# A change to a kernel

A Trainium2 kernel in raw Bass. Each change is traced through the code before it is run; then its result is given, and at the end why.

## The kernel

This version passes the check below.

~~~python
import numpy as np
import concourse.bass as bass
from concourse import mybir
from contextlib import ExitStack
F32, BF16, I32 = mybir.dt.float32, mybir.dt.bfloat16, mybir.dt.int32
ACT, ALU = mybir.ActivationFunctionType, mybir.AluOpType
BATCH, FIELDS, DIM = 2048, 39, 16
OUT = 128
DENSE, HID1, HID2 = 16, 512, 256
P = 128
TILE = 128
SUPER = 256
CHUNK = 32
COLS = CHUNK * DIM
N_SUPER = BATCH // SUPER
CHUNKS = SUPER // CHUNK
TILE_CHUNKS = TILE // CHUNK
PARTS = 3
ROWS = PARTS * FIELDS
SHIFTS = FIELDS // 2 + 1
GROUPS = -(-SHIFTS // PARTS)
LAST_ROWS = (SHIFTS - PARTS * (GROUPS - 1)) * FIELDS
SUBS = COLS // P
SUB_SAMPLES = P // DIM
MOMENTS = FIELDS + 1
TURN = DIM // 2
Z_BUFS = 4
SPLIT_AT, TURN_AT = 2, (2, 3)
GATHERED = FIELDS * 16
CONST_COLS = (GROUPS + 1) * ROWS
def group_rows(g):
    return ROWS if g < GROUPS - 1 else LAST_ROWS
def tower(nc, dense_t, ids, tables, pair_w, w1, w_top1a, w_top1b, b_top1, w_top2, b_top2, w_top3,
          select_const, ident_const, mask_const, out):
    ctx = ExitStack()
    with ctx:
        def sb(name, shape, dt=F32):
            return ctx.enter_context(nc.sbuf_tensor(name, shape, dt))
        def sem(name):
            return ctx.enter_context(nc.semaphore(name))
        pair_raw = sb("pair_raw", [ROWS, GROUPS, 2, OUT])
        w0_sb = sb("w0_sb", [ROWS, GROUPS, OUT])
        w1_sb = sb("w1_sb", [OUT, FIELDS, OUT])
        top1a_sb = sb("top1a_sb", [P, 2, HID1])
        top1b_sb = sb("top1b_sb", [DENSE, HID1])
        top2_sb = sb("top2_sb", [P, HID1 // P, HID2])
        top3_sb = sb("top3_sb", [P, HID2 // P])
        bias1_sb = sb("bias1_sb", [P, HID1 // P])
        bias2_sb = sb("bias2_sb", [P, HID2 // P])
        dense_sb = sb("dense_sb", [DENSE, BATCH])
        select_raw = sb("select_raw", [ROWS, CONST_COLS])
        select_sb = sb("select_sb", [ROWS, CONST_COLS], BF16)
        ident_raw = sb("ident_raw", [P, P])
        ident_sb = sb("ident_sb", [P, P], BF16)
        mask_sb = sb("mask_sb", [P, SUB_SAMPLES])
        idx_sb = sb("idx_sb", [P, 2, FIELDS], I32)
        emb = sb("emb", [P, 2, FIELDS * DIM])
        rest = sb("rest", [P, FIELDS * DIM])
        parts = sb("parts", [P, PARTS, FIELDS * DIM], BF16)
        cols = sb("cols", [ROWS, 2, TILE * DIM], BF16)
        base = sb("base", [ROWS, 2, COLS])
        pairs = sb("pairs", [ROWS, Z_BUFS, COLS])
        x1_sb = sb("x1_sb", [P, 2, SUBS * OUT])
        diag = sb("diag", [P, 2, SUBS, SUB_SAMPLES, MOMENTS])
        moments = sb("moments", [OUT, MOMENTS, SUPER])
        res_sb = sb("res_sb", [P, 2, SUPER])
        hid1_sb = sb("hid1_sb", [P, HID1 // P, SUPER])
        hid2_sb = sb("hid2_sb", [P, HID2 // P, SUPER])
        y_sb = sb("y_sb", [1, SUPER])
        shift_ps = [ctx.enter_context(nc.psum_tensor(f"shift_ps{i}", [P, COLS], F32)) for i in range(2)]
        x1_ps = [ctx.enter_context(nc.psum_tensor(f"x1_ps{i}", [P, SUBS * OUT], F32)) for i in range(2)]
        mom_ps = [ctx.enter_context(nc.psum_tensor(f"mom_ps{i}", [P, 512], F32)) for i in range(2)]
        misc_ps = ctx.enter_context(nc.psum_tensor("misc_ps", [P, 512], F32))
        top_ps = ctx.enter_context(nc.psum_tensor("top_ps", [P, 2, SUPER], F32))
        turn_ps = misc_ps[:, :].bitcast(BF16).rearrange("p (d b) -> p d b", b=TILE)
        MOM = SUB_SAMPLES * MOMENTS
        idx_loaded = [sem(f"idx_loaded{t}") for t in range(2)]
        gathered = [sem(f"gathered{t}") for t in range(2)]
        sel_loaded, pair_loaded, w1_loaded, top_loaded = (
            sem("sel_loaded"), sem("pair_loaded"), sem("w1_loaded"), sem("top_loaded"))
        const_ready, ones_ready, w0_ready = sem("const_ready"), sem("ones_ready"), sem("w0_ready")
        high_done, rest_done, middle_done, split_done = (
            sem("high_done"), sem("rest_done"), sem("middle_done"), sem("split_done"))
        turned, cols_done = sem("turned"), sem("cols_done")
        base_sel, base_done = sem("base_sel"), sem("base_done")
        shift_sel, pairs_done, pairs_used = sem("shift_sel"), sem("pairs_done"), sem("pairs_used")
        x1_done = sem("x1_done")
        diag_sel, diag_done = sem("diag_sel"), sem("diag_done")
        mom_sum, mom_done = sem("mom_sum"), sem("mom_done")
        cin2_sum, res_done = sem("cin2_sum"), sem("res_done")
        hid1_sum, hid1_done = sem("hid1_sum"), sem("hid1_done")
        hid2_sum, hid2_done = sem("hid2_sum"), sem("hid2_done")
        y_sum, y_done, y_stored = sem("y_sum"), sem("y_done"), sem("y_stored")
        def at_least(eng, semaphore, value):
            if not isinstance(value, int) or value > 0:
                eng.wait_ge(semaphore, value)
        def over_superblocks(eng, one):
            one(0)
            with eng.Fori(1, N_SUPER - 1) as sb_i:
                one(sb_i)
            one(N_SUPER - 1)
        def is_last(s):
            return isinstance(s, int) and s == N_SUPER - 1
        block = ctx.enter_context(nc.Block())
        @block.sync
        def _(sp):
            def load_indices(s, t):
                sp.dma_start(idx_sb[:, t, :], ids[bass.ds((2 * s + t) * TILE, TILE), :]).then_inc(
                    idx_loaded[t], 16)
            load_indices(0, 0)
            sp.dma_start(select_raw[:, :], select_const).then_inc(sel_loaded, 16)
            sp.dma_start(ident_raw[:, :], ident_const).then_inc(sel_loaded, 16)
            sp.dma_start(mask_sb[:, :], mask_const).then_inc(sel_loaded, 16)
            load_indices(0, 1)
            sp.dma_start(pair_raw[:, :, :, :], pair_w).then_inc(pair_loaded, 16)
            sp.dma_start(w1_sb[:, :, :], w1).then_inc(w1_loaded, 16)
            for dst, src in ((top1a_sb, w_top1a), (top1b_sb, w_top1b), (top2_sb, w_top2),
                             (top3_sb, w_top3), (bias1_sb, b_top1), (bias2_sb, b_top2),
                             (dense_sb, dense_t)):
                sp.dma_start(dst.ap(), src).then_inc(top_loaded, 16)
            def store_y(s):
                at_least(sp, y_done, s + 1)
                sp.dma_start(out[bass.ds(s * SUPER, SUPER), :].rearrange("b o -> o b"),
                             y_sb[:, :]).then_inc(y_stored, 16)
            def superblock(s):
                if not is_last(s):
                    for t in range(2):
                        at_least(sp, gathered[t], GATHERED * (s + 1))
                        load_indices(s + 1, t)
                if not (isinstance(s, int) and s == 0):
                    store_y(s - 1)
            over_superblocks(sp, superblock)
            store_y(N_SUPER - 1)
            sp.wait_ge(y_stored, 16 * N_SUPER)
        @block.gpsimd
        def _(pool):
            nc.gpsimd.memset(diag[:, 0], 0.0).then_inc(ones_ready, 1)
            nc.gpsimd.memset(diag[:, 1], 0.0).then_inc(ones_ready, 1)
            def superblock(s):
                for t in range(2):
                    for f in range(FIELDS):
                        pool.indirect_dma_start(
                            out=emb[:, t, f * DIM:(f + 1) * DIM], out_offset=None, in_=tables[f],
                            in_offset=bass.IndirectOffsetOnAxis(ap=idx_sb[:, t, f:f + 1], axis=0),
                        ).then_inc(gathered[t], 16)
                if not is_last(s):
                    pool.wait_ge(idx_loaded[0], 16 * (s + 2))
                    pool.wait_ge(idx_loaded[1], 16 * (s + 2))
                    pool.wait_ge(rest_done, 2 * (s + 1))
            pool.wait_ge(idx_loaded[0], 16)
            pool.wait_ge(idx_loaded[1], 16)
            over_superblocks(pool, superblock)
        @block.scalar
        def _(act):
            act.wait_ge(sel_loaded, 48)
            nc.scalar.copy(select_sb[:, :], select_raw[:, :]).then_inc(const_ready, 1)
            nc.scalar.copy(ident_sb[:, :], ident_raw[:, :]).then_inc(const_ready, 1)
            def high_part(s, t):
                act.wait_ge(gathered[t], GATHERED * (s + 1))
                at_least(act, turned, 2 * (2 * s + t))
                nc.scalar.copy(parts[:, 0, :], emb[:, t, :]).then_inc(high_done, 1)
            def middle_part(s, t):
                act.wait_ge(rest_done, 2 * s + t + 1)
                nc.scalar.copy(parts[:, 1, :], rest[:, :]).then_inc(middle_done, 1)
            def store_cols(s, t, half):
                act.wait_ge(turned, 2 * (2 * s + t) + half + 1)
                dst = cols[:, t, :].rearrange("p (b d) -> p b d", d=DIM)[:, :, half * TURN:(half + 1) * TURN]
                nc.scalar.copy(dst, turn_ps[:ROWS].rearrange("p d b -> p b d")).then_inc(cols_done, 1)
            def store_base(c, k):
                act.wait_ge(base_sel, c + 1)
                at_least(act, pairs_done, GROUPS * (c - 1))
                nc.scalar.copy(base[:, k % 2, :], misc_ps[:ROWS, :]).then_inc(base_done, 1)
            def store_x1(c, k):
                act.wait_ge(pairs_used, GROUPS * (c + 1))
                at_least(act, mom_sum, SUBS * (c - 1))
                nc.scalar.copy(x1_sb[:, k % 2, :], x1_ps[k % 2][:, :]).then_inc(x1_done, 1)
            def store_moments(c, k, j):
                act.wait_ge(mom_sum, SUBS * c + j + 1)
                first = (k * SUBS + j) * SUB_SAMPLES
                nc.scalar.copy(moments[:, :, first:first + SUB_SAMPLES],
                               mom_ps[j % 2][:, :MOM].rearrange("p (b m) -> p m b", m=MOMENTS)).then_inc(mom_done, 1)
            def store_results(s):
                act.wait_ge(cin2_sum, s + 1)
                act.wait_ge(mom_done, SUBS * CHUNKS * (s + 1))
                nc.scalar.copy(res_sb[:, 0, :], moments[:, FIELDS, :]).then_inc(res_done, 1)
                nc.scalar.copy(res_sb[:, 1, :], top_ps[:, 0, :]).then_inc(res_done, 1)
            def hidden1(s, half):
                act.wait_ge(hid1_sum, 2 * s + half + 1)
                for j in range(2):
                    o = 2 * half + j
                    nc.scalar.activation(hid1_sb[:, o, :], top_ps[:, j, :], ACT.Relu,
                                         bias=bias1_sb[:, o:o + 1]).then_inc(hid1_done, 1)
            def hidden2(s):
                act.wait_ge(hid2_sum, s + 1)
                for j in range(HID2 // P):
                    nc.scalar.activation(hid2_sb[:, j, :], top_ps[:, j, :], ACT.Relu,
                                         bias=bias2_sb[:, j:j + 1]).then_inc(hid2_done, 1)
            def store_result(s):
                act.wait_ge(y_sum, s + 1)
                at_least(act, y_stored, 16 * s)
                nc.scalar.copy(y_sb[:, :], top_ps[0:1, 0, :]).then_inc(y_done, 1)
            TOP_STEPS = [store_results, lambda s: hidden1(s, 0), lambda s: hidden1(s, 1), hidden2, store_result]
            def superblock(s):
                first = isinstance(s, int) and s == 0
                for k in range(CHUNKS):
                    c = CHUNKS * s + k
                    before = not (first and k == 0)
                    after = not (is_last(s) and k == CHUNKS - 1)
                    split = k % TILE_CHUNKS == SPLIT_AT and not (is_last(s) and k // TILE_CHUNKS)
                    turn = k % TILE_CHUNKS in TURN_AT and not (is_last(s) and k // TILE_CHUNKS)
                    t = (k // TILE_CHUNKS + 1) % 2
                    s_t = s if t else s + 1
                    k1 = (k - 1) % CHUNKS
                    if before:
                        store_x1(c - 1, k1)
                        store_moments(c - 1, k1, 0)
                    if turn and k % TILE_CHUNKS == TURN_AT[1]:
                        store_cols(s_t, t, 1)
                    if after:
                        store_base(c + 1, k + 1)
                    if split:
                        high_part(s_t, t)
                    if before:
                        store_moments(c - 1, k1, 1)
                    if split:
                        middle_part(s_t, t)
                    if before:
                        store_moments(c - 1, k1, 2)
                        store_moments(c - 1, k1, 3)
                    if turn and k % TILE_CHUNKS == TURN_AT[0]:
                        store_cols(s_t, t, 0)
                    if not first and k < len(TOP_STEPS):
                        TOP_STEPS[k](s - 1)
            high_part(0, 0)
            middle_part(0, 0)
            store_cols(0, 0, 0)
            store_cols(0, 0, 1)
            store_base(0, 0)
            act.wait_ge(top_loaded, 7 * 16)
            over_superblocks(act, superblock)
            c = N_SUPER * CHUNKS - 1
            store_x1(c, CHUNKS - 1)
            for j in range(SUBS):
                store_moments(c, CHUNKS - 1, j)
            for step in TOP_STEPS:
                step(N_SUPER - 1)
        @block.vector
        def _(dve):
            def rest_part(s, t):
                dve.wait_ge(high_done, 2 * s + t + 1)
                nc.vector.tensor_tensor(rest[:, :], emb[:, t, :], parts[:, 0, :], ALU.subtract).then_inc(rest_done, 1)
            def low_part(s, t):
                dve.wait_ge(middle_done, 2 * s + t + 1)
                nc.vector.tensor_tensor(parts[:, 2, :], rest[:, :], parts[:, 1, :], ALU.subtract).then_inc(split_done, 1)
            def multiply(c, k, g):
                n, nk = GROUPS * c + g, GROUPS * k + g
                if g == 0:
                    dve.wait_ge(base_done, c + 1)
                dve.wait_ge(shift_sel, n + 1)
                at_least(dve, pairs_used, n + 1 - Z_BUFS)
                r = group_rows(g)
                nc.vector.tensor_tensor(pairs[:r, nk % Z_BUFS, :], base[:r, k % 2, :], shift_ps[nk % 2][:r, :],
                                        ALU.mult).then_inc(pairs_done, 1)
            def fill_diagonal(c, k):
                dve.wait_ge(diag_sel, c + 1)
                at_least(dve, mom_sum, SUBS * (c - 1))
                fields = misc_ps[:, :SUBS * FIELDS].rearrange("p (j m) -> p j m", m=FIELDS)
                shape = [P, SUBS, SUB_SAMPLES, FIELDS]
                nc.vector.tensor_tensor(
                    diag[:, k % 2, :, :, 0:FIELDS], fields.unsqueeze(2).to_broadcast(shape),
                    mask_sb[:, :].unsqueeze(1).unsqueeze(3).to_broadcast(shape), ALU.mult,
                ).then_inc(diag_done, 1)
            dve.wait_ge(ones_ready, 2)
            dve.wait_ge(sel_loaded, 48)
            for b in range(2):
                nc.vector.tensor_copy(diag[:, b, :, :, FIELDS],
                                      mask_sb[:, :].unsqueeze(1).to_broadcast([P, SUBS, SUB_SAMPLES])).then_inc(ones_ready, 1)
            dve.wait_ge(pair_loaded, 16)
            nc.vector.tensor_tensor(w0_sb[:, :, :], pair_raw[:, :, 0, :], pair_raw[:, :, 1, :], ALU.add).then_inc(w0_ready, 1)
            rest_part(0, 0)
            low_part(0, 0)
            def superblock(s):
                for k in range(CHUNKS):
                    c = CHUNKS * s + k
                    split = k % TILE_CHUNKS == SPLIT_AT and not (is_last(s) and k // TILE_CHUNKS)
                    t = (k // TILE_CHUNKS + 1) % 2
                    s_t = s if t else s + 1
                    for g in range(GROUPS):
                        multiply(c, k, g)
                        if split and g == 3:
                            rest_part(s_t, t)
                        if split and g == 5:
                            low_part(s_t, t)
                    fill_diagonal(c, k)
            over_superblocks(dve, superblock)
        @block.tensor
        def _(pe):
            mm = nc.tensor.matmul
            def turn(s, t, half):
                pe.wait_ge(split_done, 2 * s + t + 1)
                by_dim = parts[:, :, :].rearrange("p a (m d) -> p d (a m)", d=DIM)
                for i in range(TURN):
                    last = nc.tensor.transpose(turn_ps[:ROWS, i, :], by_dim[:, half * TURN + i, :], ident_sb[:, :])
                last.then_inc(turned, 1)
            def column_range(k):
                first = k % TILE_CHUNKS * COLS
                return cols[:, k // TILE_CHUNKS % 2, first:first + COLS]
            def select_base(c, k):
                mm(misc_ps[:ROWS, :], select_sb[:, GROUPS * ROWS:], column_range(k),
                   start=True, stop=True).then_inc(base_sel, 1)
            def select_shift(k, g):
                r = group_rows(g)
                mm(shift_ps[(GROUPS * k + g) % 2][:r, :], select_sb[:, g * ROWS:g * ROWS + r], column_range(k),
                   start=True, stop=True).then_inc(shift_sel, 1)
            def select_diagonal(k):
                for j in range(SUBS):
                    last = mm(misc_ps[:, j * FIELDS:(j + 1) * FIELDS], column_range(k)[:, j * P:(j + 1) * P],
                              select_sb[:, GROUPS * ROWS:GROUPS * ROWS + FIELDS], start=True, stop=True)
                last.then_inc(diag_sel, 1)
            def cin1(c, k, g):
                r = group_rows(g)
                if g == 0:
                    at_least(pe, x1_done, c - 1)
                for j in range(SUBS):
                    last = mm(x1_ps[k % 2][:, j * OUT:(j + 1) * OUT],
                              pairs[:r, (GROUPS * k + g) % Z_BUFS, j * P:(j + 1) * P], w0_sb[:r, g, :],
                              start=(g == 0 and j == 0), stop=(g == GROUPS - 1), skip_group_check=True)
                last.then_inc(pairs_used, 1)
            def sum_moments(c, k, j):
                if j == 0:
                    pe.wait_ge(x1_done, c + 1)
                    pe.wait_ge(diag_done, c + 1)
                at_least(pe, mom_done, SUBS * c + j - 1)
                mm(mom_ps[j % 2][:, :MOM], x1_sb[:, k % 2, j * OUT:(j + 1) * OUT], diag[:, k % 2, j, :, :],
                   start=True, stop=True).then_inc(mom_sum, 1)
            def cin2(s):
                pe.wait_ge(mom_done, SUBS * CHUNKS * (s + 1))
                at_least(pe, y_done, s)
                for m in range(FIELDS):
                    last = mm(top_ps[:, 0, :], w1_sb[:, m, :], moments[:, m, :], start=(m == 0), stop=(m == FIELDS - 1))
                last.then_inc(cin2_sum, 1)
            def hidden1(s, half):
                if half:
                    pe.wait_ge(hid1_done, 4 * s + 2)
                else:
                    pe.wait_ge(res_done, 2 * (s + 1))
                for j in range(2):
                    o = (2 * half + j) * P
                    for i in range(2):
                        mm(top_ps[:, j, :], top1a_sb[:, i, o:o + P], res_sb[:, i, :], start=(i == 0), stop=False)
                    last = mm(top_ps[:, j, :], top1b_sb[:, o:o + P], dense_sb[:, bass.ds(s * SUPER, SUPER)],
                              start=False, stop=True)
                last.then_inc(hid1_sum, 1)
            def hidden2(s):
                pe.wait_ge(hid1_done, 4 * (s + 1))
                for j in range(HID2 // P):
                    for i in range(HID1 // P):
                        last = mm(top_ps[:, j, :], top2_sb[:, i, j * P:(j + 1) * P], hid1_sb[:, i, :],
                                  start=(i == 0), stop=(i == HID1 // P - 1))
                last.then_inc(hid2_sum, 1)
            def result(s):
                pe.wait_ge(hid2_done, 2 * (s + 1))
                for i in range(HID2 // P):
                    last = mm(top_ps[0:1, 0, :], top3_sb[:, i:i + 1], hid2_sb[:, i, :],
                              start=(i == 0), stop=(i == HID2 // P - 1))
                last.then_inc(y_sum, 1)
            TOP_STEPS = [cin2, lambda s: hidden1(s, 0), lambda s: hidden1(s, 1), hidden2, result]
            pe.wait_ge(const_ready, 2)
            turn(0, 0, 0)
            pe.wait_ge(cols_done, 1)
            turn(0, 0, 1)
            pe.wait_ge(cols_done, 2)
            select_base(0, 0)
            select_shift(0, 0)
            select_shift(0, 1)
            pe.wait_ge(w0_ready, 1)
            pe.wait_ge(ones_ready, 4)
            pe.wait_ge(w1_loaded, 16)
            pe.wait_ge(top_loaded, 7 * 16)
            def superblock(s):
                first = isinstance(s, int) and s == 0
                for k in range(CHUNKS):
                    c = CHUNKS * s + k
                    before = not (first and k == 0)
                    after = not (is_last(s) and k == CHUNKS - 1)
                    turning = k % TILE_CHUNKS in TURN_AT and not (is_last(s) and k // TILE_CHUNKS)
                    t = (k // TILE_CHUNKS + 1) % 2
                    s_t = s if t else s + 1
                    for g in range(GROUPS):
                        pe.wait_ge(pairs_done, GROUPS * c + g + 1)
                        ahead = GROUPS * k + g + 2
                        if after or g + 2 < GROUPS:
                            select_shift(ahead // GROUPS, ahead % GROUPS)
                        cin1(c, k, g)
                        if g == 1 and turning and k % TILE_CHUNKS == TURN_AT[1]:
                            pe.wait_ge(diag_done, c)
                            pe.wait_ge(cols_done, 2 * (2 * s_t + t) + 1)
                            turn(s_t, t, 1)
                        if g == 2 and after:
                            at_least(pe, diag_done, c)
                            pe.wait_ge(cols_done, 2 * (2 * s + (k + 1) // TILE_CHUNKS + 1))
                            select_base(c + 1, k + 1)
                        if 1 <= g <= SUBS and before:
                            sum_moments(c - 1, (k - 1) % CHUNKS, g - 1)
                        if g == 4:
                            pe.wait_ge(base_done, c + (2 if after else 1))
                            select_diagonal(k)
                        if g == GROUPS - 1 and turning and k % TILE_CHUNKS == TURN_AT[0]:
                            pe.wait_ge(diag_done, c + 1)
                            turn(s_t, t, 0)
                    if not first and k < len(TOP_STEPS):
                        TOP_STEPS[k](s - 1)
            over_superblocks(pe, superblock)
            c = N_SUPER * CHUNKS - 1
            for j in range(SUBS):
                sum_moments(c, CHUNKS - 1, j)
            for step in TOP_STEPS:
                step(N_SUPER - 1)
def select_constant():
    part_field = np.arange(ROWS) % FIELDS
    blocks = []
    for g in range(GROUPS + 1):
        shift, m = np.divmod(np.arange(ROWS), FIELDS)
        wanted = (m + PARTS * g + shift) % FIELDS if g < GROUPS else m
        blocks.append(part_field[:, None] == wanted[None, :])
    return np.concatenate(blocks, axis=1).astype(np.float32)
def pair_rows():
    shift, m = np.divmod(np.arange(ROWS), FIELDS)
    s = shift[:, None] + PARTS * np.arange(GROUPS)[None, :]
    n = (m[:, None] + s) % FIELDS
    return m[:, None] * FIELDS + n, n * FIELDS + m[:, None], s
def kernel(**inputs):
    import concourse.bacc as bacc
    from concourse.bass_utils import run_bass_kernel_spmd
    a = {k: np.ascontiguousarray(v) for k, v in inputs.items()}
    w0, rows = a["L0_rec_W0"], pair_rows()
    pair_w = np.stack([w0[rows[0]], w0[rows[1]]], axis=2)
    pair_w[rows[2] == 0, 1] = 0
    pair_w[rows[2] >= SHIFTS] = 0
    arrays = {
        "dense_t": a["dense_ctx"].T,
        "ids": a["ids"],
        **{f"tbl_{f}": a[f"tbl_{f}"] for f in range(FIELDS)},
        "pair_w": pair_w,
        "w1": a["L0_rec_W1"].reshape(FIELDS, OUT, OUT).transpose(1, 0, 2),
        "w_top1a": a["W_top1"][:2 * P].reshape(2, P, HID1).transpose(1, 0, 2),
        "w_top1b": a["W_top1"][2 * P:],
        "b_top1": a["b_top1"].reshape(HID1 // P, P).T,
        "w_top2": a["W_top2"].reshape(HID1 // P, P, HID2).transpose(1, 0, 2),
        "b_top2": a["b_top2"].reshape(HID2 // P, P).T,
        "w_top3": a["W_top3"][:, 0].reshape(HID2 // P, P).T,
        "select_const": select_constant(),
        "ident_const": np.eye(P, dtype=np.float32),
        "mask_const": (np.arange(P)[:, None] // DIM == np.arange(SUB_SAMPLES)).astype(np.float32),
    }
    arrays = {f"in_{k}": np.ascontiguousarray(v) for k, v in arrays.items()}
    nc = bacc.Bacc("TRN2", target_bir_lowering=False, num_devices=1)
    ap = {k[3:]: nc.dram_tensor(k, v.shape, mybir.dt.from_np(v.dtype), kind="ExternalInput").ap()
          for k, v in arrays.items()}
    out = nc.dram_tensor("out_y", (BATCH, 1), F32, kind="ExternalOutput").ap()
    tower(nc, ap["dense_t"], ap["ids"], [ap[f"tbl_{f}"] for f in range(FIELDS)], ap["pair_w"], ap["w1"],
          ap["w_top1a"], ap["w_top1b"], ap["b_top1"], ap["w_top2"], ap["b_top2"], ap["w_top3"],
          ap["select_const"], ap["ident_const"], ap["mask_const"], out)
    r = run_bass_kernel_spmd(nc, [arrays], core_ids=[0])
    return r.results[0]["out_y"]
~~~

## The check

Each version is built for the chip and then run in the instruction-level simulator with its race detector on. The run must end, and the outputs must be finite and agree with the reference within bounds. A version can fail by a data race, a semaphore race, a deadlock, NaN or inf, wrong values, a read of memory that it has not written, or a refusal by the build. The simulator fills memory that was never written with NaN and refuses most reads of bytes that still belong to an earlier tile.

## Change 1, to the kernel above

~~~diff
--- before.py
+++ after.py
@@ -17,17 +17,32 @@
 TILE_CHUNKS = TILE // CHUNK
 PARTS = 3
 ROWS = PARTS * FIELDS
-SHIFTS = FIELDS // 2 + 1
-GROUPS = -(-SHIFTS // PARTS)
-LAST_ROWS = (SHIFTS - PARTS * (GROUPS - 1)) * FIELDS
+ROTATIONS = ((0, 1, 6, 31, 0), (0, 2, 12, 23, 13), (0, 3, 7, 22))
+SLOTS = 5
+SLOT_DMAS = [16 * sum(u < len(r) for r in ROTATIONS) for u in range(SLOTS)]
+SLOT_PAIRS = ((0, 1), (0, 2), (1, 2), (0, 3), (1, 3), (2, 3), (0, 4))
+GROUPS = len(SLOT_PAIRS)
+LAST_ROWS = 2 * FIELDS
 SUBS = COLS // P
 SUB_SAMPLES = P // DIM
 MOMENTS = FIELDS + 1
 TURN = DIM // 2
 Z_BUFS = 4
-SPLIT_AT, TURN_AT = 2, (2, 3)
 GATHERED = FIELDS * 16
-CONST_COLS = (GROUPS + 1) * ROWS
+def split_chunk(k, start):
+    return k % TILE_CHUNKS == (2 if start and k < TILE_CHUNKS else 1)
+def shared_uses(k, start, last):
+    at = k % TILE_CHUNKS
+    if start and k < TILE_CHUNKS:
+        uses = {2: [(0, "base"), (2, "diag")], 3: [(0, "turn0"), (2, "turn1"), (4, "base"), (5, "diag")]}.get(at)
+    else:
+        uses = {2: [(0, "base"), (2, "diag"), (4, "turn0"), (6, "turn1")], 3: [(1, "base"), (3, "diag")]}.get(at)
+    uses = uses or [(0, "base"), (2, "diag")]
+    if last and k == CHUNKS - 1:
+        uses = [u for u in uses if u[1] != "base"]
+    if last and k >= TILE_CHUNKS:
+        uses = [u for u in uses if "turn" not in u[1]]
+    return uses
 def group_rows(g):
     return ROWS if g < GROUPS - 1 else LAST_ROWS
 def tower(nc, dense_t, ids, tables, pair_w, w1, w_top1a, w_top1b, b_top1, w_top2, b_top2, w_top3,
@@ -48,17 +63,18 @@
         bias1_sb = sb("bias1_sb", [P, HID1 // P])
         bias2_sb = sb("bias2_sb", [P, HID2 // P])
         dense_sb = sb("dense_sb", [DENSE, BATCH])
-        select_raw = sb("select_raw", [ROWS, CONST_COLS])
-        select_sb = sb("select_sb", [ROWS, CONST_COLS], BF16)
+        select_raw = sb("select_raw", [ROWS, ROWS])
+        select_sb = sb("select_sb", [ROWS, ROWS], BF16)
         ident_raw = sb("ident_raw", [P, P])
         ident_sb = sb("ident_sb", [P, P], BF16)
         mask_sb = sb("mask_sb", [P, SUB_SAMPLES])
-        idx_sb = sb("idx_sb", [P, 2, FIELDS], I32)
-        emb = sb("emb", [P, 2, FIELDS * DIM])
+        ids_sb = sb("ids_sb", [P, 2 * N_SUPER + 2, FIELDS], I32)
+        idx_sb = sb("idx_sb", [P, 2, 2, FIELDS], I32)
+        emb = sb("emb", [P, 2, 2, FIELDS * DIM])
         rest = sb("rest", [P, FIELDS * DIM])
         parts = sb("parts", [P, PARTS, FIELDS * DIM], BF16)
         cols = sb("cols", [ROWS, 2, TILE * DIM], BF16)
-        base = sb("base", [ROWS, 2, COLS])
+        slots = sb("slots", [ROWS, 2, SLOTS, COLS])
         pairs = sb("pairs", [ROWS, Z_BUFS, COLS])
         x1_sb = sb("x1_sb", [P, 2, SUBS * OUT])
         diag = sb("diag", [P, 2, SUBS, SUB_SAMPLES, MOMENTS])
@@ -67,23 +83,25 @@
         hid1_sb = sb("hid1_sb", [P, HID1 // P, SUPER])
         hid2_sb = sb("hid2_sb", [P, HID2 // P, SUPER])
         y_sb = sb("y_sb", [1, SUPER])
-        shift_ps = [ctx.enter_context(nc.psum_tensor(f"shift_ps{i}", [P, COLS], F32)) for i in range(2)]
+        waited = sb("waited", [1, 2])
         x1_ps = [ctx.enter_context(nc.psum_tensor(f"x1_ps{i}", [P, SUBS * OUT], F32)) for i in range(2)]
         mom_ps = [ctx.enter_context(nc.psum_tensor(f"mom_ps{i}", [P, 512], F32)) for i in range(2)]
         misc_ps = ctx.enter_context(nc.psum_tensor("misc_ps", [P, 512], F32))
         top_ps = ctx.enter_context(nc.psum_tensor("top_ps", [P, 2, SUPER], F32))
         turn_ps = misc_ps[:, :].bitcast(BF16).rearrange("p (d b) -> p d b", b=TILE)
         MOM = SUB_SAMPLES * MOMENTS
-        idx_loaded = [sem(f"idx_loaded{t}") for t in range(2)]
+        ids_loaded, idx_ready = sem("ids_loaded"), sem("idx_ready")
         gathered = [sem(f"gathered{t}") for t in range(2)]
         sel_loaded, pair_loaded, w1_loaded, top_loaded = (
             sem("sel_loaded"), sem("pair_loaded"), sem("w1_loaded"), sem("top_loaded"))
+        waited_ready = sem("waited_ready")
         const_ready, ones_ready, w0_ready = sem("const_ready"), sem("ones_ready"), sem("w0_ready")
         high_done, rest_done, middle_done, split_done = (
             sem("high_done"), sem("rest_done"), sem("middle_done"), sem("split_done"))
         turned, cols_done = sem("turned"), sem("cols_done")
         base_sel, base_done = sem("base_sel"), sem("base_done")
-        shift_sel, pairs_done, pairs_used = sem("shift_sel"), sem("pairs_done"), sem("pairs_used")
+        slot_loaded = [[sem(f"slot_loaded{b}_{u}") for u in range(SLOTS)] for b in range(2)]
+        pairs_done, pairs_used = sem("pairs_done"), sem("pairs_used")
         x1_done = sem("x1_done")
         diag_sel, diag_done = sem("diag_sel"), sem("diag_done")
         mom_sum, mom_done = sem("mom_sum"), sem("mom_done")
@@ -104,14 +122,19 @@
         block = ctx.enter_context(nc.Block())
         @block.sync
         def _(sp):
-            def load_indices(s, t):
-                sp.dma_start(idx_sb[:, t, :], ids[bass.ds((2 * s + t) * TILE, TILE), :]).then_inc(
-                    idx_loaded[t], 16)
-            load_indices(0, 0)
+            def rotate(c, k):
+                sp.wait_ge(base_done, c + 1)
+                b = k % 2
+                for u in range(1, SLOTS):
+                    for j in range(PARTS):
+                        if u < len(ROTATIONS[j]):
+                            r = ROTATIONS[j][u]
+                            sp.dma_start(slots[j * FIELDS:(j + 1) * FIELDS, b, u, :],
+                                         slots[r:r + FIELDS, b, 0, :]).then_inc(slot_loaded[b][u], 16)
+            sp.dma_start(ids_sb[:, :, :], ids).then_inc(ids_loaded, 16)
             sp.dma_start(select_raw[:, :], select_const).then_inc(sel_loaded, 16)
             sp.dma_start(ident_raw[:, :], ident_const).then_inc(sel_loaded, 16)
             sp.dma_start(mask_sb[:, :], mask_const).then_inc(sel_loaded, 16)
-            load_indices(0, 1)
             sp.dma_start(pair_raw[:, :, :, :], pair_w).then_inc(pair_loaded, 16)
             sp.dma_start(w1_sb[:, :, :], w1).then_inc(w1_loaded, 16)
             for dst, src in ((top1a_sb, w_top1a), (top1b_sb, w_top1b), (top2_sb, w_top2),
@@ -122,13 +145,14 @@
                 at_least(sp, y_done, s + 1)
                 sp.dma_start(out[bass.ds(s * SUPER, SUPER), :].rearrange("b o -> o b"),
                              y_sb[:, :]).then_inc(y_stored, 16)
+            rotate(0, 0)
             def superblock(s):
-                if not is_last(s):
-                    for t in range(2):
-                        at_least(sp, gathered[t], GATHERED * (s + 1))
-                        load_indices(s + 1, t)
-                if not (isinstance(s, int) and s == 0):
-                    store_y(s - 1)
+                start = isinstance(s, int) and s == 0
+                for k in range(CHUNKS):
+                    if not (is_last(s) and k == CHUNKS - 1):
+                        rotate(CHUNKS * s + k + 1, (k + 1) % CHUNKS)
+                    if k == 5 and not start:
+                        store_y(s - 1)
             over_superblocks(sp, superblock)
             store_y(N_SUPER - 1)
             sp.wait_ge(y_stored, 16 * N_SUPER)
@@ -136,20 +160,31 @@
         def _(pool):
             nc.gpsimd.memset(diag[:, 0], 0.0).then_inc(ones_ready, 1)
             nc.gpsimd.memset(diag[:, 1], 0.0).then_inc(ones_ready, 1)
-            def superblock(s):
+            def superblock(s, b):
                 for t in range(2):
                     for f in range(FIELDS):
                         pool.indirect_dma_start(
-                            out=emb[:, t, f * DIM:(f + 1) * DIM], out_offset=None, in_=tables[f],
-                            in_offset=bass.IndirectOffsetOnAxis(ap=idx_sb[:, t, f:f + 1], axis=0),
+                            out=emb[:, b, t, f * DIM:(f + 1) * DIM], out_offset=None, in_=tables[f],
+                            in_offset=bass.IndirectOffsetOnAxis(ap=idx_sb[:, b, t, f:f + 1], axis=0),
                         ).then_inc(gathered[t], 16)
-                if not is_last(s):
-                    pool.wait_ge(idx_loaded[0], 16 * (s + 2))
-                    pool.wait_ge(idx_loaded[1], 16 * (s + 2))
-                    pool.wait_ge(rest_done, 2 * (s + 1))
-            pool.wait_ge(idx_loaded[0], 16)
-            pool.wait_ge(idx_loaded[1], 16)
-            over_superblocks(pool, superblock)
+            def before_next(s):
+                for t in range(2):
+                    pool.wait_ge(gathered[t], GATHERED * (s + 1))
+                pool.wait_ge(idx_ready, s + 2)
+                at_least(pool, rest_done, 2 * s)
+                pool.wait_ge(waited_ready, s + 1)
+                nc.gpsimd.tensor_tensor(waited[:, 1:2], waited[:, 0:1], waited[:, 0:1], ALU.add).then_inc(waited_ready, 1)
+            nc.gpsimd.memset(waited[:, :], 0.0).then_inc(waited_ready, 1)
+            pool.wait_ge(waited_ready, 1)
+            pool.wait_ge(idx_ready, 1)
+            superblock(0, 0)
+            before_next(0)
+            with pool.Fori(0, N_SUPER // 2 - 1) as pair:
+                superblock(2 * pair + 1, 1)
+                before_next(2 * pair + 1)
+                superblock(2 * pair + 2, 0)
+                before_next(2 * pair + 2)
+            superblock(N_SUPER - 1, 1)
         @block.scalar
         def _(act):
             act.wait_ge(sel_loaded, 48)
@@ -158,7 +193,7 @@
             def high_part(s, t):
                 act.wait_ge(gathered[t], GATHERED * (s + 1))
                 at_least(act, turned, 2 * (2 * s + t))
-                nc.scalar.copy(parts[:, 0, :], emb[:, t, :]).then_inc(high_done, 1)
+                nc.scalar.copy(parts[:, 0, :], emb[:, s % 2, t, :]).then_inc(high_done, 1)
             def middle_part(s, t):
                 act.wait_ge(rest_done, 2 * s + t + 1)
                 nc.scalar.copy(parts[:, 1, :], rest[:, :]).then_inc(middle_done, 1)
@@ -169,7 +204,7 @@
             def store_base(c, k):
                 act.wait_ge(base_sel, c + 1)
                 at_least(act, pairs_done, GROUPS * (c - 1))
-                nc.scalar.copy(base[:, k % 2, :], misc_ps[:ROWS, :]).then_inc(base_done, 1)
+                nc.scalar.copy(slots[:, k % 2, 0, :], misc_ps[:ROWS, :]).then_inc(base_done, 1)
             def store_x1(c, k):
                 act.wait_ge(pairs_used, GROUPS * (c + 1))
                 at_least(act, mom_sum, SUBS * (c - 1))
@@ -205,30 +240,25 @@
                 for k in range(CHUNKS):
                     c = CHUNKS * s + k
                     before = not (first and k == 0)
-                    after = not (is_last(s) and k == CHUNKS - 1)
-                    split = k % TILE_CHUNKS == SPLIT_AT and not (is_last(s) and k // TILE_CHUNKS)
-                    turn = k % TILE_CHUNKS in TURN_AT and not (is_last(s) and k // TILE_CHUNKS)
+                    split = split_chunk(k, first) and not (is_last(s) and k >= TILE_CHUNKS)
                     t = (k // TILE_CHUNKS + 1) % 2
                     s_t = s if t else s + 1
+                    uses = dict(shared_uses(k, first, is_last(s)))
                     k1 = (k - 1) % CHUNKS
                     if before:
                         store_x1(c - 1, k1)
-                        store_moments(c - 1, k1, 0)
-                    if turn and k % TILE_CHUNKS == TURN_AT[1]:
-                        store_cols(s_t, t, 1)
-                    if after:
-                        store_base(c + 1, k + 1)
-                    if split:
-                        high_part(s_t, t)
-                    if before:
-                        store_moments(c - 1, k1, 1)
-                    if split:
-                        middle_part(s_t, t)
-                    if before:
-                        store_moments(c - 1, k1, 2)
-                        store_moments(c - 1, k1, 3)
-                    if turn and k % TILE_CHUNKS == TURN_AT[0]:
-                        store_cols(s_t, t, 0)
+                    for g in range(GROUPS):
+                        use = uses.get(g)
+                        if use == "base":
+                            store_base(c + 1, k + 1)
+                        elif use in ("turn0", "turn1"):
+                            store_cols(s_t, t, int(use[-1]))
+                        if 1 <= g <= SUBS and before:
+                            store_moments(c - 1, k1, g - 1)
+                        if split and g == 4:
+                            high_part(s_t, t)
+                        if split and g == 6:
+                            middle_part(s_t, t)
                     if not first and k < len(TOP_STEPS):
                         TOP_STEPS[k](s - 1)
             high_part(0, 0)
@@ -248,18 +278,21 @@
         def _(dve):
             def rest_part(s, t):
                 dve.wait_ge(high_done, 2 * s + t + 1)
-                nc.vector.tensor_tensor(rest[:, :], emb[:, t, :], parts[:, 0, :], ALU.subtract).then_inc(rest_done, 1)
+                nc.vector.tensor_tensor(rest[:, :], emb[:, s % 2, t, :], parts[:, 0, :], ALU.subtract).then_inc(rest_done, 1)
             def low_part(s, t):
                 dve.wait_ge(middle_done, 2 * s + t + 1)
                 nc.vector.tensor_tensor(parts[:, 2, :], rest[:, :], parts[:, 1, :], ALU.subtract).then_inc(split_done, 1)
-            def multiply(c, k, g):
+            def multiply(s, k, g):
+                c = CHUNKS * s + k
                 n, nk = GROUPS * c + g, GROUPS * k + g
+                a, b = SLOT_PAIRS[g]
                 if g == 0:
                     dve.wait_ge(base_done, c + 1)
-                dve.wait_ge(shift_sel, n + 1)
+                if a == 0:
+                    dve.wait_ge(slot_loaded[k % 2][b], SLOT_DMAS[b] * (CHUNKS // 2 * s + k // 2 + 1))
                 at_least(dve, pairs_used, n + 1 - Z_BUFS)
                 r = group_rows(g)
-                nc.vector.tensor_tensor(pairs[:r, nk % Z_BUFS, :], base[:r, k % 2, :], shift_ps[nk % 2][:r, :],
+                nc.vector.tensor_tensor(pairs[:r, nk % Z_BUFS, :], slots[:r, k % 2, a, :], slots[:r, k % 2, b, :],
                                         ALU.mult).then_inc(pairs_done, 1)
             def fill_diagonal(c, k):
                 dve.wait_ge(diag_sel, c + 1)
@@ -270,6 +303,11 @@
                     diag[:, k % 2, :, :, 0:FIELDS], fields.unsqueeze(2).to_broadcast(shape),
                     mask_sb[:, :].unsqueeze(1).unsqueeze(3).to_broadcast(shape), ALU.mult,
                 ).then_inc(diag_done, 1)
+            def take_indices(s, b):
+                nc.vector.tensor_copy(idx_sb[:, b], ids_sb[:, bass.ds(2 * s, 2), :]).then_inc(idx_ready, 1)
+            dve.wait_ge(ids_loaded, 16)
+            take_indices(0, 0)
+            take_indices(1, 1)
             dve.wait_ge(ones_ready, 2)
             dve.wait_ge(sel_loaded, 48)
             for b in range(2):
@@ -280,18 +318,21 @@
             rest_part(0, 0)
             low_part(0, 0)
             def superblock(s):
+                first = isinstance(s, int) and s == 0
                 for k in range(CHUNKS):
-                    c = CHUNKS * s + k
-                    split = k % TILE_CHUNKS == SPLIT_AT and not (is_last(s) and k // TILE_CHUNKS)
+                    split = split_chunk(k, first) and not (is_last(s) and k >= TILE_CHUNKS)
                     t = (k // TILE_CHUNKS + 1) % 2
                     s_t = s if t else s + 1
                     for g in range(GROUPS):
-                        multiply(c, k, g)
-                        if split and g == 3:
-                            rest_part(s_t, t)
-                        if split and g == 5:
-                            low_part(s_t, t)
-                    fill_diagonal(c, k)
+                        multiply(s, k, g)
+                    fill_diagonal(CHUNKS * s + k, k)
+                    if split:
+                        rest_part(s_t, t)
+                        low_part(s_t, t)
+                    if k == 3 and not is_last(s):
+                        for tile in range(2):
+                            dve.wait_ge(gathered[tile], GATHERED * (s + 1))
+                        take_indices(s + 2, s % 2)
             over_superblocks(dve, superblock)
         @block.tensor
         def _(pe):
@@ -306,16 +347,12 @@
                 first = k % TILE_CHUNKS * COLS
                 return cols[:, k // TILE_CHUNKS % 2, first:first + COLS]
             def select_base(c, k):
-                mm(misc_ps[:ROWS, :], select_sb[:, GROUPS * ROWS:], column_range(k),
+                mm(misc_ps[:ROWS, :], select_sb[:, :], column_range(k),
                    start=True, stop=True).then_inc(base_sel, 1)
-            def select_shift(k, g):
-                r = group_rows(g)
-                mm(shift_ps[(GROUPS * k + g) % 2][:r, :], select_sb[:, g * ROWS:g * ROWS + r], column_range(k),
-                   start=True, stop=True).then_inc(shift_sel, 1)
             def select_diagonal(k):
                 for j in range(SUBS):
                     last = mm(misc_ps[:, j * FIELDS:(j + 1) * FIELDS], column_range(k)[:, j * P:(j + 1) * P],
-                              select_sb[:, GROUPS * ROWS:GROUPS * ROWS + FIELDS], start=True, stop=True)
+                              select_sb[:, 0:FIELDS], start=True, stop=True)
                 last.then_inc(diag_sel, 1)
             def cin1(c, k, g):
                 r = group_rows(g)
@@ -371,43 +408,49 @@
             turn(0, 0, 1)
             pe.wait_ge(cols_done, 2)
             select_base(0, 0)
-            select_shift(0, 0)
-            select_shift(0, 1)
             pe.wait_ge(w0_ready, 1)
             pe.wait_ge(ones_ready, 4)
             pe.wait_ge(w1_loaded, 16)
             pe.wait_ge(top_loaded, 7 * 16)
+            def shared_use(s, k, use):
+                first, last = isinstance(s, int) and s == 0, is_last(s)
+                uses = [u for _, u in shared_uses(k, first, last)]
+                c, t = CHUNKS * s + k, (k // TILE_CHUNKS + 1) % 2
+                s_t = s if t else s + 1
+                if use != uses[0]:
+                    prior, kp = uses[uses.index(use) - 1], k
+                elif first and k == 0:
+                    prior, kp = "base", -1
+                else:
+                    prior, kp = shared_uses((k - 1) % CHUNKS, first, last and k > 0)[-1][1], k - 1
+                if prior == "base":
+                    pe.wait_ge(base_done, c - k + kp + 2)
+                elif prior == "diag":
+                    pe.wait_ge(diag_done, c - k + kp + 1)
+                else:
+                    tiles = 2 * s + k // TILE_CHUNKS + (1 if kp // TILE_CHUNKS == k // TILE_CHUNKS else 0)
+                    pe.wait_ge(cols_done, 2 * tiles + int(prior[-1]) + 1)
+                if use == "base":
+                    if (k + 1) % TILE_CHUNKS == 0:
+                        pe.wait_ge(cols_done, 2 * (2 * s + (k + 1) // TILE_CHUNKS + 1))
+                    select_base(c + 1, (k + 1) % CHUNKS)
+                elif use == "diag":
+                    select_diagonal(k)
+                else:
+                    turn(s_t, t, int(use[-1]))
             def superblock(s):
                 first = isinstance(s, int) and s == 0
                 for k in range(CHUNKS):
                     c = CHUNKS * s + k
                     before = not (first and k == 0)
-                    after = not (is_last(s) and k == CHUNKS - 1)
-                    turning = k % TILE_CHUNKS in TURN_AT and not (is_last(s) and k // TILE_CHUNKS)
-                    t = (k // TILE_CHUNKS + 1) % 2
-                    s_t = s if t else s + 1
+                    uses = dict(shared_uses(k, first, is_last(s)))
                     for g in range(GROUPS):
+                        if g in uses:
+                            shared_use(s, k, uses[g])
                         pe.wait_ge(pairs_done, GROUPS * c + g + 1)
-                        ahead = GROUPS * k + g + 2
-                        if after or g + 2 < GROUPS:
-                            select_shift(ahead // GROUPS, ahead % GROUPS)
                         cin1(c, k, g)
-                        if g == 1 and turning and k % TILE_CHUNKS == TURN_AT[1]:
-                            pe.wait_ge(diag_done, c)
-                            pe.wait_ge(cols_done, 2 * (2 * s_t + t) + 1)
-                            turn(s_t, t, 1)
-                        if g == 2 and after:
-                            at_least(pe, diag_done, c)
-                            pe.wait_ge(cols_done, 2 * (2 * s + (k + 1) // TILE_CHUNKS + 1))
-                            select_base(c + 1, k + 1)
                         if 1 <= g <= SUBS and before:
                             sum_moments(c - 1, (k - 1) % CHUNKS, g - 1)
-                        if g == 4:
-                            pe.wait_ge(base_done, c + (2 if after else 1))
-                            select_diagonal(k)
-                        if g == GROUPS - 1 and turning and k % TILE_CHUNKS == TURN_AT[0]:
-                            pe.wait_ge(diag_done, c + 1)
-                            turn(s_t, t, 0)
                     if not first and k < len(TOP_STEPS):
                         TOP_STEPS[k](s - 1)
             over_superblocks(pe, superblock)
@@ -417,29 +460,25 @@
             for step in TOP_STEPS:
                 step(N_SUPER - 1)
 def select_constant():
-    part_field = np.arange(ROWS) % FIELDS
-    blocks = []
-    for g in range(GROUPS + 1):
-        shift, m = np.divmod(np.arange(ROWS), FIELDS)
-        wanted = (m + PARTS * g + shift) % FIELDS if g < GROUPS else m
-        blocks.append(part_field[:, None] == wanted[None, :])
-    return np.concatenate(blocks, axis=1).astype(np.float32)
+    rows = np.arange(ROWS) % FIELDS
+    return (rows[:, None] == rows[None, :]).astype(np.float32)
 def pair_rows():
-    shift, m = np.divmod(np.arange(ROWS), FIELDS)
-    s = shift[:, None] + PARTS * np.arange(GROUPS)[None, :]
-    n = (m[:, None] + s) % FIELDS
-    return m[:, None] * FIELDS + n, n * FIELDS + m[:, None], s
+    j, m = np.divmod(np.arange(ROWS), FIELDS)
+    turn = np.array([[r[u] if u < len(r) else -1 for u in range(SLOTS)] for r in ROTATIONS])
+    a, b = np.array(SLOT_PAIRS).T
+    x, y = ((m[:, None] + turn[j][:, i]) % FIELDS for i in (a, b))
+    return x * FIELDS + y, y * FIELDS + x, x == y, (turn[j][:, a] < 0) | (turn[j][:, b] < 0)
 def kernel(**inputs):
     import concourse.bacc as bacc
     from concourse.bass_utils import run_bass_kernel_spmd
     a = {k: np.ascontiguousarray(v) for k, v in inputs.items()}
     w0, rows = a["L0_rec_W0"], pair_rows()
     pair_w = np.stack([w0[rows[0]], w0[rows[1]]], axis=2)
-    pair_w[rows[2] == 0, 1] = 0
-    pair_w[rows[2] >= SHIFTS] = 0
+    pair_w[rows[2], 1] = 0
+    pair_w[rows[3]] = 0
     arrays = {
         "dense_t": a["dense_ctx"].T,
-        "ids": a["ids"],
+        "ids": np.pad(a["ids"], ((0, SUPER), (0, 0))).reshape(-1, TILE, FIELDS).transpose(1, 0, 2),
         **{f"tbl_{f}": a[f"tbl_{f}"] for f in range(FIELDS)},
         "pair_w": pair_w,
         "w1": a["L0_rec_W1"].reshape(FIELDS, OUT, OUT).transpose(1, 0, 2),
~~~

### Trace

1. Hunks in order.
- Constants: `SHIFTS` and `CONST_COLS` go; `ROTATIONS`, `SLOT_PAIRS`, `SLOT_DMAS` and `shared_uses` come; `GROUPS` stays 7, `LAST_ROWS` = 78.
- Buffers: `select_*` shrink to [117,117]; `ids_sb` [128,18,39] is new; `idx_sb` and `emb` double; `base` becomes `slots` [117,2,5,512]; `shift_ps` goes; `waited` is new.
- Semaphores: `ids_loaded`, `idx_ready`, `waited_ready` and `slot_loaded[2][5]` come; `idx_loaded` and `shift_sel` go.
- sync: `rotate` issues SBUF-to-SBUF copies. gpsimd: superblock pairs by buffer, `before_next`.
- scalar: new order of misc uses. vector: `multiply` reads two slots; `take_indices`. tensor: `shared_use` replaces the inline waits.
- Host: new `select_constant`, `pair_rows`, padded `ids`.

2. Pair coverage. Slot 0 has rotation 0 in all parts; `SLOT_DMAS` = [48,48,48,48,32].
Part 0 (0,1,6,31,0): pairs give 1, 6, 5, 31→8, 30→9, 25→14, and (0,4) gives 0.
Part 1 (0,2,12,23,13): 2, 12, 10, 23→16, 21→18, 11, 13.
Part 2 (0,3,7,22): 3, 7, 4, 22→17, 19, 15.
The set is 0..19 once each. `pair_w[rows[2], 1] = 0` zeroes the doubled self term at rotation 0. Group 6 uses 78 rows, parts 0 and 1. `rows[3]` zeroes part 2 there. The weights are right.

3. Rotation source. `slots[r:r + FIELDS, b, 0, :]` with r at most 31 covers rows 31..69, inside 117. Rows repeat field m every 39, so row r+m holds field (r+m)%39. `select_constant` keeps the threefold sum of high, middle and low parts, so slot 0 holds the full value on all 117 rows. The copy is legal for DMA, whose partitions come from dim 0.

4. SBUF space per partition, roughly. Old: `base` 4 KiB, `select` 936×6 = 5.6 KB. New: `slots` 20 KiB, `ids_sb` 2.8 KB, `emb` +5 KB, `idx` +0.3 KB.
Totals: pair_raw 7168, w0 3584, w1 19968, top1a 4096, top1b 2048, top2 4096, dense 8192, select 702, ident 768, ids 2808, idx 624, emb 9984, rest 2496, parts 3744, cols 8192, slots 20480, pairs 8192, x1 4096, diag 10240, moments 40960, res 2048, hid1 4096, hid2 2048, y 1024, small 100. That is about 172 kB, below 208 KiB. PSUM drops two banks to six.

5. Start-up. `take_indices(0,0)` and `(1,1)` come before any wait that needs pool. Pool waits `idx_ready` 1, gathers superblock 0; `before_next(0)` waits gathered, idx_ready 2, `waited_ready` 1, then adds and increments. The waited index for s needs s+1: memset gives 1 and each add one more. The add reads column 0 and writes column 1; its predecessor is waited for. Pool may run superblock 1 into `emb[:,1]` freely.
`before_next(1)` requires idx_ready 3, that is `take_indices(2,0)` from vector superblock 0 at k=3, and rest_done 2, the reads of `emb[:,0]`. Both arrive. Superblocks for pool: 0, pairs 0..2 give 1..6, then 7. `N_SUPER // 2 - 1` = 3. Correct.

6. Is `take_indices(s+2)` overwriting indices in use? It waits `gathered[tile]` at 624·(s+1), all gathers of superblock s done, whose buffer is s%2. Inside Fori s runs over 1..6 as a register, and `s % 2` is used for `emb[:, s % 2, t, :]` and `idx_sb[:, b]`. Does the symbolic modulo give a usable index? The old code has modulos of Python ints only, such as `k % 2`. Bass expressions are lowered to register operations; support for `%` is not printed. The dynamic index on `emb` would be an address 4992 bytes times the remainder, and a plain integer index with an expression is likewise an unprinted form, although `bass.ds(s * SUPER, ...)` shows dynamic slices. The builder's handling is left out, so no fault rests on it.
At s=6, `take_indices(8,0)` reads `ids_sb[:, 16:18]`, which the pad of 256 rows supplies: (2048+256)/128 = 18. In bounds.

7. `gathered` semaphore: each superblock adds 624 per tile, and `before_next` makes pool wait for each total before issuing more. A wait for 624·(s+1) therefore counts only gathers up to s. That closes mixing.

8. `slot_loaded[b][u]`: three DMAs per chunk, k and k+2 share it. Vector at k waits `SLOT_DMAS[b]*(4s + k//2 + 1)`. Can DMAs of chunk c+2 increment before that wait is met? `rotate(c+2)` waits base_done c+3; `store_base(c+2)` waits pairs_done 7(c+1), every multiply of chunk c, including its slot waits. Closed. Slots being overwritten by `rotate(c+2)`: the same chain orders the multiplies of c. Slot 0 rewritten by `store_base(c+2)` while rotate(c) DMAs still read it: multiply of c waits on all of u=1..4 with full counts (groups 0, 1, 3, 6 have a=0). Closed, and read order for groups 2, 4, 5 follows earlier waits on the same queue.

9. `misc_ps` order, ordinary chunk: uses (0 base, 2 diag). At c=0: prior "base", kp=-1, waits base_done 0-0-1+2 = 1. Then select_base(1), then diag waits base_done c+2 = 2. At c=1, base waits the prior diag: kp=k-1, diag_done c = 1. Right.
k=2 first: (0 base)(2 diag). k=3 first: turn0 waits diag_done 3; turn1 waits prior turn0: kp=k, tiles = 0+0+1 = 1, cols_done 3. base waits turn1: cols_done 4, and the `(k+1)%4==0` wait is 2·(0+1+1) = 4. diag waits base_done 5. Right: tile 1 has s_t=0, t=1.
k=4 in s=0: start but not k<4, so its uses are the ordinary ones; the prior is k=3's last use, diag.
k=6: base, diag, turn0 (waits diag_done 7), turn1: tiles = 0+1+1 = 2, cols_done 5, which is tile 2 half 0. k=7: prior turn1, kp=6, same half, tiles 2, cols_done 6. base at 7 needs 2·(0+2+1) = 6. Good.

10. Overwriting `cols` while used: turn for t=0 at k=6 writes `cols[:,0]`, read by chunks 0–3, whose last select_diagonal(3) is waited through diag_done. For t=1 at s≥1, k=2 writes `cols[:,1]`, used by chunks 4–7 of s-1; diag_done of chunk k=2 covers it. At k=2 the base for chunk 3 uses `cols[:,0]`. Fine.

11. Deadlock walk at k=6, s=0 (split k=5). Vector at k=5: seven multiplies, fill_diagonal, rest, low. Scalar at k=5: g=4 high_part, g=5,6 nothing, middle_part waits rest_done, which follows vector's multiplies of chunk 5. Those need pairs_used from tensor (chunk 5, g up to 2), whose waits include: select_base(6) at g=0 and diag at g=2 needing base_done 7 from scalar g=0. sum_moments j needs mom_done j-1, from scalar g=1..4 before high_part. No cycle. fill_diagonal(5) needs diag_sel, done at g=2, and mom_sum of chunk 3.
Scalar high_part waits `gathered` s+1 = 1: pool's early run supplies it; `turned` 2·2 = 4 is satisfied by turns 0 and 1.

12. At k=6 scalar: g=4 store_cols turn0 waits turned; tensor turn at g=4 waits split_done 3 (after low_part) and diag_done 7, fill_diagonal of chunk 6, which follows vector's seven multiplies at k=6. Those need pairs_used up to n+1-4 = 7·6+3, i.e. cin1 g=0..2 complete: multiply g=6 waits pairs_used 45. Tensor finishes g=3 before its turn, giving 46. Fine. turn1 at g=6 waits cols_done, scalar g=4. store_moments j=3 comes at scalar g=4 after store_cols, and sum_moments 3 at tensor g=4 after the turn. Fine.
First superblock k=3: turn0 at g=0 waits diag_done 3; turn1 at g=2; base at g=4 waits cols_done 4; diag at g=5 base_done 5. Scalar matches 0, 2, 4. k=3 steady: base at g=1, diag at g=3 with multiply g=6 needing cin1 g=2. Fine. Vector's chunk k=4 waits slot loads of base_done 5; sync keeps up.

13. Vector k=3 waits gathered 624·(s+1), pool's superblock s, which needs idx_ready s+1 and rest_done 2(s-1), both earlier. rest_done target at `before_next(s)`: 2s, tiles up to s-1, covering `emb[:, (s+1)%2]`. Good. That rest_part also follows high_part's read, through high_done.

14. Other shared memory: `rest` is rewritten by rest_part after middle_part's read, ordered by low_part's middle_done wait. `parts[:,0]` overwrite waits turned, and low reads `parts[:,1]` before split_done. `x1_ps` start flag unchanged. Store of y at k=5: y_done s from TOP_STEPS k=4. Sync at k=5 first rotates c+1 = 6, needing base_done, then waits y_done s; scalar reaches store_result at k=4, which waits y_stored 16(s-1), the earlier store. Fine.

15. Vector quadrant rule: both slot inputs and `emb`/`parts` start at partition 0. `waited` on gpsimd reads SBUF, legal. `ids_sb` copy is I32 to I32; values below 2^24 convert exactly.

16. Weighing. Waits and counts close in every walk. Riskiest access is `rotate` reusing `slots`, closed by `at_least(act, pairs_done, GROUPS * (c - 1))` with the `slot_loaded` waits. Residual doubt: `s % 2` as a register index, and race-detector ordering through that chain. The version is forecast to pass.

Verdict before the run: it passes the check (chance of passing: 71 in 100).

### Result

The version passed the check.

## Why change 1 passed

A near version failed with a data race:

~~~text
RaceCondition: Single-core race (core 0)
READ(waited) without proper synchronization with prior op WRITE(waited) which is Pool instruction #87, but this READ is only synchronized with Pool instructions through #7.
Prior Instruction I-635 :  PL TensorTensor wait:S[idx_ready]>=2 out=[dt.float32@waited_set:[[1, 1], [1, 1]]] in=[dt.float32@waited_set:[[1, 1], [1, 1]], dt.float32@waited_set:[[1, 1], [1, 1]]] op=AluOpType.add 
Current Instruction I-891 :  PL TensorTensor wait:S[rest_done]>=R[Pool_tmp_888] out=[dt.float32@waited_set:[[1, 1], [1, 1]]] in=[dt.float32@waited_set:[[1, 1], [1, 1]], dt.float32@waited_set:[[1, 1], [1, 1]]] op=AluOpType.add 
~~~

From that version to this one:

~~~diff
--- before.py
+++ after.py
@@ -84,5 +84,5 @@
         hid2_sb = sb("hid2_sb", [P, HID2 // P, SUPER])
         y_sb = sb("y_sb", [1, SUPER])
-        waited = sb("waited", [1, 1])
+        waited = sb("waited", [1, 2])
         x1_ps = [ctx.enter_context(nc.psum_tensor(f"x1_ps{i}", [P, SUBS * OUT], F32)) for i in range(2)]
         mom_ps = [ctx.enter_context(nc.psum_tensor(f"mom_ps{i}", [P, 512], F32)) for i in range(2)]
@@ -173,5 +173,6 @@
                 pool.wait_ge(idx_ready, s + 2)
                 at_least(pool, rest_done, 2 * s)
-                nc.gpsimd.tensor_tensor(waited[:, :], waited[:, :], waited[:, :], ALU.add)
+                pool.wait_ge(waited_ready, s + 1)
+                nc.gpsimd.tensor_tensor(waited[:, 1:2], waited[:, 0:1], waited[:, 0:1], ALU.add).then_inc(waited_ready, 1)
             nc.gpsimd.memset(waited[:, :], 0.0).then_inc(waited_ready, 1)
             pool.wait_ge(waited_ready, 1)
@@ -422,5 +423,5 @@
                     prior, kp = "base", -1
                 else:
-                    prior, kp = shared_uses((k - 1) % CHUNKS, first, False)[-1][1], k - 1
+                    prior, kp = shared_uses((k - 1) % CHUNKS, first, last and k > 0)[-1][1], k - 1
                 if prior == "base":
                     pe.wait_ge(base_done, c - k + kp + 2)
~~~

The easiest place to break is the Pool scratch `waited` in `before_next`. The near version's add read and wrote one element, `waited[:, :]`, with no increment. Its message names the pair: the add I-891 reads what the earlier add I-635 wrote (Pool instruction #87), yet is synchronized with Pool only through #7. The deciding rule behind the message: a later Pool instruction that reads what an earlier one wrote needs a wait that covers the writer, or an explicit drain between them, whatever the program order.

Here the inputs are `waited[:, 0:1]`, written only by the memset. Each add writes column 1 and increments `waited_ready`. Before it, `pool.wait_ge(waited_ready, s + 1)` counts the memset plus s earlier adds, so that wait orders the repeated writes to column 1 as well.

The last differing line, `last and k > 0`, keeps another place right. In the last superblock chunk 6 makes no turn, so at k = 7 the prior use is diag and the wait is `diag_done` 63. With `False`, the prior would be "turn1" and the wait `cols_done` 2·16 + 2 = 34, while 16 tiles give only 32, so tensor would wait for ever. Not run: the near version stopped at the race.

On a chip. No chip run of this version is shown, and a pass in the simulator leaves that open.

The trace in hindsight. The forecast was right. Step 5 decided it: "reads column 0 and writes column 1; its predecessor is waited for". Step 8's "three DMAs per chunk" is false for slot 4, which has two (`SLOT_DMAS` 32); slots 1 to 3 have three. Step 11's "`gathered` s+1 = 1" is false: at k = 5 of superblock 0 the call is `high_part(1, 0)`, which waits for 624·2 = 1248, supplied by Pool's superblock 1. Its "g=5,6 nothing" is also off, since `middle_part` runs at g = 6; neither changes the outcome. The walks in steps 9 to 12 cover the first superblock, with brief later cases. Chunk 7 of the last one, where the `last and k > 0` line matters, was not traced, so step 16's "close in every walk" leaves it out. Step 6 left `s % 2` on a register to the unprinted builder; the pass settles that it builds and indexes correctly in the simulator. Step 15's "values below 2^24" rests on table sizes that are not printed.

To carry over. When a change adds Pool compute on a small scratch tile, check that each read or rewrite of it is behind a wait that covers the earlier Pool write, or an explicit drain. When waits are derived from a schedule table, also evaluate the last trip, where entries are removed.
